# A change to a kernel

A Trainium2 kernel in raw Bass. Each change is traced through the code before it is run; then its result is given, and at the end why.

## The inputs

From the reference program:

~~~python
kernel_name = 'mk_flamingo_gated_d2_seqx_r4_6bc519'
~~~

The reference program's inputs, by name, type and shape:

~~~text
x: float32 [8, 512, 256]
ctx_1024: float32 [8, 512, 256]
fside_BxSx4_0: float32 [8, 512, 4]
g_xattn: float32 [2]
g_ffn: float32 [2]
L0_xattn_Wq: float32 [1024, 256]
L0_xattn_bq: float32 [1024]
L0_xattn_Wk: float32 [1024, 256]
L0_xattn_bk: float32 [1024]
L0_xattn_Wv: float32 [1024, 256]
L0_xattn_bv: float32 [1024]
L0_xattn_Wo: float32 [256, 1024]
L0_xattn_bo: float32 [256]
L0_xattn_Wg: float32 [16, 16]
L0_xattn_bg: float32 [16]
L0_ffn_in_proj_w: float32 [768, 256]
L0_ffn_in_proj_b: float32 [768]
L0_ffn_out_proj_w: float32 [256, 256]
L0_ffn_out_proj_b: float32 [256]
L0_ffn_ln1_g: float32 [256]
L0_ffn_ln1_b: float32 [256]
L0_ffn_ln2_g: float32 [256]
L0_ffn_ln2_b: float32 [256]
L0_ffn_wg: float32 [256, 8]
L0_ffn_w1: float32 [8, 256, 1024]
L0_ffn_b1: float32 [8, 1024]
L0_ffn_w2: float32 [8, 1024, 256]
L0_ffn_b2: float32 [8, 256]
L1_xattn_WQ: float32 [256, 256]
L1_xattn_bQ: float32 [256]
L1_xattn_WK: float32 [256, 256]
L1_xattn_bK: float32 [256]
L1_xattn_WV: float32 [256, 256]
L1_xattn_bV: float32 [256]
L1_xattn_Wl: float32 [256, 2048]
L1_xattn_bl: float32 [256]
L1_ffn_W_fc: float32 [1024, 256]
L1_ffn_W_proj: float32 [256, 1024]
~~~

## The kernel

This version passes the check below. Parts that the changes do not touch are left out, as marked.

~~~python
import math
from contextlib import ExitStack, contextmanager
import numpy as np
import concourse.bass as bass
from concourse import mybir
F32 = mybir.dt.float32
F16 = mybir.dt.float16
ALU = mybir.AluOpType
ACT = mybir.ActivationFunctionType
AXIS_X = mybir.AxisListType.X
P = 128
B, S, D = 8, 512, 256
C = D // P
T = B * S
H0, DK = 16, 64
PAIRS = H0 // 2
HG = H0 // 4
QB = S // P
NT = S // 32
KT = S // P
HM, DM = 4, 64
E, FF = 8, 1024
CAP = T // E
WAVE = 1000.0
TURN = 6.283185
ROUND = 12582912.0
WSCALE = 64.0
CLIP = 1e-6
EPS = 1e-5
MASKED = -1e30
SEP = 9
class Mark:
    def __init__(self, sem, value, order=0):
        self.sem, self.value, self.order = sem, value, order
def latest(marks):
    by_sem = {}
    for m in marks:
        if m is not None and (m.sem not in by_sem or by_sem[m.sem].order < m.order):
            by_sem[m.sem] = m
    return by_sem.values()
class Counter:
    def __init__(self, nc, name, table, prime=0):
        self.name, self.sem, self.table = name, nc.alloc_semaphore(name), table
        self.base, self.k, self.frames = prime, 0, []
        self.total = 0
    def enter(self, loop, i):
        per = self.table["per"].get((loop, self.name), 1)
        self.frames.append((loop, self.base, self.k, per, self.total))
        self.base, self.k = (self.base + self.k) + i * per if per else self.base + self.k, 0
    def leave(self, rounds):
        loop, base, k, _, _ = self.frames.pop()
        per = self.table["new_per"][(loop, self.name)] = self.k
        self.base, self.k = base, k + rounds * per
    def mark(self, ins, name=None, step=1):
        ins.then_inc(self.sem, step)
        self.k += step
        self.total += step
        if name is not None:
            self.table["new_names"][(self.name, name)] = self.k
        return Mark(self.sem, self.base + self.k, self.total)
    def now(self):
        return Mark(self.sem, self.base + self.k, self.total)
    def before(self, name):
        per, entered = self.frames[-1][3:]
        k = self.table["names"].get((self.name, name), 1) - per
        return Mark(self.sem, self.base + k, entered + k)
class Engine:
    def __init__(self, nc, name, eng, table, prime):
        self.e = eng
        self.count = Counter(nc, name, table, prime)
        if prime:
            eng.sem_inc(self.count.sem, prime)
    def wait(self, *marks):
        for m in latest(marks):
            self.e.wait_ge(m.sem, m.value)
    def __call__(self, ins_of, *marks, name=None):
        self.wait(*marks)
        return self.count.mark(ins_of(self.e), name)
def build(nc, table, io):
    o = io.__getitem__
    PRIME = 1200
# ... lines 82 to 85 left out
    dmas = {}
    def dma_counter(name):
        if name not in dmas:
            dmas[name] = Counter(nc, "dma_" + name, table)
            assert not loops, name
        return dmas[name]
    loops = []
    @contextmanager
    def loop(name, n):
        with nc.Fori(0, n) as i:
            loops.append(name)
            every = [pe.count, act.count, dve.count, pool.count, *dmas.values()]
            for c in every:
                c.enter(name, i)
            yield i
            for c in every:
                c.leave(n)
            loops.pop()
    def load(name, dst, src, *marks, eng=None):
        q = eng or nc.sync
        for m in latest(marks):
            q.wait_ge(m.sem, m.value)
        return dma_counter(name).mark(q.dma_start(dst, src), step=16)
    for name in ("const", "wx", "x", "xres", "ctx", "x1out", "z", "w1", "w2", "b1", "wb", "x1in", "ctx1", "out"):
        dma_counter(name)
    def barrier():
        nc.all_engine_barrier()
    def sb(ctx, name, shape, dt=F32):
        return ctx.enter_context(nc.sbuf_tensor(name, shape, dt))
    x1_dram = nc.dram_tensor("x1_scratch", (B, C, P, S), F32, kind="Internal").ap()
    with ExitStack() as top:
        bank = [top.enter_context(nc.psum_tensor(f"bank{i}", [P, 512], F32)) for i in range(8)]
        ident = sb(top, "ident", [P, P])
# ... lines 119 to 123 left out
        def col(name, c=0):
            k = COLS.index((name, c))
            return cols[:, k:k + 1]
        load("const", ident[:, :], o("ident"))
        load("const", cols[:, :], o("cols"))
        c_in = load("const", gates[:, :], o("gates").partition_broadcast(P))
# ... lines 130 to 133 left out
        TX0, TX1, TF0, TF1 = (tanh_g[:, i:i + 1] for i in range(4))
        def matmul(out, pairs, *marks, name=None):
            pe.wait(*marks)
            for n, (lhsT, rhs) in enumerate(pairs):
                last = nc.tensor.matmul(out, lhsT, rhs, start=(n == 0), stop=(n == len(pairs) - 1))
            return pe.count.mark(last, name)
        def interleave(*streams):
            left = list(streams)
            while left:
                for pair in list(left):
                    for _ in range(pair[1]):
                        if next(pair[0], left) is left:
                            left.remove(pair)
                            break
        def layernorm(src, dst, sq, std, mean_ps, var_ps, ready, free, scale=None, shift=None,
                      shaped=lambda a: a):
            out = []
            for _ in layernorm_steps(src, dst, sq, std, mean_ps, var_ps, ready, free, scale, shift, shaped, out):
                pass
            return out
        def layernorm_steps(src, dst, sq, std, mean_ps, var_ps, ready, free, scale=None, shift=None,
                            shaped=lambda a: a, out=None):
            m_mean = matmul(mean_ps, [(ones_mean[:, :], src(c)) for c in range(C)], *ready, *free)
            yield
            m_sq = []
            for c in range(C):
                m_c = dve(lambda e: e.tensor_tensor(shaped(dst(c)), src(c), shaped(mean_ps), ALU.subtract), m_mean)
                m_sq.append(act(lambda e: e.activation(sq[:, c, :], dst(c), ACT.Square), m_c))
            yield
            m_var = matmul(var_ps, [(ones_mean[:, :], sq[:, c, :]) for c in range(C)], m_sq[-1])
            m_std = act(lambda e: e.activation(std[:, :], var_ps, ACT.Sqrt, bias=eps_col[:, 0:1]), m_var)
            yield
            m_r = dve(lambda e: e.reciprocal(std[:, :], std[:, :]), m_std)
            for c in range(C):
                m = dve(lambda e: e.tensor_tensor(dst(c), dst(c), std[:, :], ALU.mult), m_r)
                if scale is not None:
                    m = dve(lambda e: e.tensor_scalar(dst(c), dst(c), scale(c), shift(c), ALU.mult, ALU.add), m)
                out.append(m)
            yield
        with ExitStack() as ctx:
# ... lines 174 to 189 left out
            xres = sb(ctx, "xres", [P, C, S])
# ... lines 191 to 242 left out
            def load_next(b):
                load("x", xin[:, :, :], o("xT")[bass.ds(b, 1)].rearrange("o c p s -> p (o c) s"))
                load("x", box[:, :], o("boxT")[bass.ds(b, 1)].rearrange("o k s -> (o k) s"))
                load("ctx", cin[:, :, :], o("ctxT")[bass.ds(b, 1)].rearrange("o c p s -> p (o c) s"))
            def keys(banks):
                for i in range(PAIRS):
                    k = banks[i % 2]
                    m = matmul(bank[k][:, :], [(wk[:, c, i * P:(i + 1) * P], cin[:, c, :]) for c in range(C)],
                               dmas["ctx"].now(), bank_free[k])
                    bank_free[k] = act(lambda e: e.activation(kT[:, i, :], bank[k][:, :], ACT.Identity,
                                                              bias=col("bk", i)), m)
                    yield
            def values_by_key(banks):
                for i in range(2 * KT):
                    kt, n, k = i // 2, i % 2, banks[i % 2]
                    m = matmul(bank[k][:, :], [(cin[:, c, kt * P:(kt + 1) * P], wv[:, c, n * 512:(n + 1) * 512])
                                               for c in range(C)], dmas["ctx"].now(), bank_free[k])
                    bank_free[k] = act(lambda e: e.activation(vv[:, kt, n * 512:(n + 1) * 512], bank[k][:, :],
                                                              ACT.Copy), m)
                    yield
            def queries(banks, heads_read):
                m_xn = []
                yield from layernorm_steps(lambda c: xin[:, c, :], lambda c: xn[:, c, :], lnsq, std,
                                           bank[banks[0]][:, :], bank[banks[1]][:, :], [dmas["x"].now()],
                                           [bank_free[k] for k in banks], out=m_xn)
                for i in range(PAIRS):
                    k = banks[i % 2]
                    m = matmul(bank[k][:, :], [(wq[:, c, i * P:(i + 1) * P], xn[:, c, :]) for c in range(C)],
                               *m_xn, bank_free[k])
                    bank_free[k] = dve(lambda e: e.tensor_scalar(qT[:, i, :], bank[k][:, :], col("bq", i),
                                                                 DK ** -0.5, ALU.add, ALU.mult), m, *heads_read)
                    yield
# ... lines 275 to 286 left out
                def clip(j0):
                    for j in range(j0, j0 + 4):
                        m = act(lambda e: e.activation(feat32[:, j, 0, :], rb, ACT.Abs, bias=cen_b[:, 0, j:j + 1]))
                        m = dve(lambda e: e.tensor_scalar(feat32[:, j, 0, :], feat32[:, j, 0, :],
                                                          cen_b[:, 1, j:j + 1], 1e-3, ALU.mult, ALU.max), m)
                    return m
                def wrap(j0, m):
                    quad = slice(j0, j0 + 4)
                    m = dve(lambda e: e.tensor_scalar(feat32[:, quad, 0, :], feat32[:, quad, 0, :],
                                                      col("pix_freq"), None, ALU.mult), m)
                    m = dve(lambda e: e.tensor_scalar(feat32[:, quad, 1, :], feat32[:, quad, 0, :],
                                                      ROUND, -ROUND, ALU.add, ALU.add), m)
                    return dve(lambda e: e.tensor_tensor(feat32[:, quad, 0, :], feat32[:, quad, 0, :],
                                                         feat32[:, quad, 1, :], ALU.subtract), m)
# ... lines 301 to 375 left out
            def block_diagonals(g, q, *marks):
                s = g % 2
                act.wait(*marks)
                for h in range(2):
                    rows = slice(64 * h, 64 * h + 64)
                    src = qT[rows, 2 * g:2 * g + 2, bass.ds(q * P, P)].rearrange("p a (j i) -> p a j i", i=32)
                    act(lambda e: e.activation(qbd[rows, s, :, :, 32 * h:32 * h + 32], src, ACT.Copy))
                for h in range(4):
                    rows = slice(32 * h, 32 * h + 32)
                    src = sepA[rows, g, bass.ds(q * P, P)].rearrange("p (j i) -> p j i", i=32)
                    m = act(lambda e: e.activation(abd[rows, s, :, 32 * h:32 * h + 32], src, ACT.Copy))
                return m
            def transition(done, b):
                read = []
                last = project_out(done, read) if done is not None else iter(())
                next(last, None)
                interleave((features(b, [4, 5]), 2), (keys([2, 3]), 1), (last, 1), (values_by_key([4, 5]), 1),
                           (queries([6, 7], read), 1))
                block_diagonals(0, 0, dve.count.now())
                if done is not None:
                    m = dmas["x1out"].now()
                    nc.sync.wait_ge(m.sem, m.value)
                barrier()
            def attention_tiles():
                with loop("qblock", QB) as q:
                    NTILE = HG * QB
# ... lines 402 to 406 left out
                    def finish_tile(t):
                        s = t % 2
                        free = m_TR[t - 2] if t >= 2 else pe.count.before(f"tr{t + 14}")
                        m_stt[t] = dve(lambda e: e.scalar_tensor_tensor(
                            pb[:, s, :], Gb[s][:, :], CLIP * WSCALE, eb[:, s, :], ALU.max, ALU.mult,
                            accum_out=small[:, s, 0:1]), m_G[t], m_exp[t], free, name=f"stt{t}")
                        m = dve(lambda e: e.reciprocal(small[:, s, 1:2], small[:, s, 0:1]), m_stt[t])
                        m_P[t] = dve(lambda e: e.tensor_scalar(pb[:, s, :], pb[:, s, :], small[:, s, 1:2], None,
                                                               ALU.mult), m, name=f"P{t}")
# ... lines 416 to 490 left out
            def attention():
                attention_tiles()
                barrier()
            def tiles_of(b, more):
                load("xres", xres[:, :, :], o("xT")[bass.ds(b, 1)].rearrange("o c p s -> p (o c) s"))
                if more:
                    load_next(b + 1)
                attention()
# ... lines 499 to 506 left out
            nc.sync.wait_ge(dmas["x1out"].now().sem, dmas["x1out"].now().value)
            barrier()
        with ExitStack() as outer:
# ... lines 510 to 520 left out
                sq = sb(ctx, "sq", [P, C, 512])
# ... lines 522 to 632 left out
            with ExitStack() as ctx:
# ... lines 634 to 638 left out
                NTT = T // P
# ... lines 640 to 646 left out
                dve(lambda e: e.memset(ones[:, :], 1.0))
                nc.sync.wait_ge(m_w.sem, m_w.value)
                barrier()
                with loop("logits", B) as b:
                    for c in range(C):
                        m = dve(lambda e: e.tensor_copy(ys[:, c, :], y1T[:, c, bass.ds(b * S, S)]),
                                pe.count.before("lg"), name="ys")
                    pe.wait(m, dve.count.before("lgc"))
                    for t in range(KT):
                        for c in range(C):
# ... lines 657 to 663 left out
                def chain(ins_of):
                    return dve(ins_of, dve.count.now())
# ... lines 666 to 675 left out
                m = act(lambda e: e.activation(wrk[:, :, :], wrk[:, :, :], ACT.Exp), m_hot)
                dve.wait(m)
                chain(lambda e: e.tensor_reduce(top1[:, :, 0], wrk[:, :, :], AXIS_X, ALU.add))
                chain(lambda e: e.reciprocal(top1[:, :, 0], top1[:, :, 0]))
                flat = "p t e -> p (t e)"
                m_in = matmul(bank[0][:, 0:NTT * E], [(tri[:, :], hot[:, :, :].rearrange(flat))], m_hot)
                m_tot = matmul(bank[1][:, 0:NTT * E], [(ones[:, :], hot[:, :, :].rearrange(flat))])
                dve.wait(m_tot)
                chain(lambda e: e.memset(pre[0][:, 0:1, :], 0.0))
                chain(lambda e: e.tensor_copy(pre[0][:, 1:NTT, :].rearrange(flat), bank[1][:, 0:(NTT - 1) * E]))
# ... lines 686 to 699 left out
            with ExitStack() as ctx:
                w1q = sb(ctx, "w1q", [P, C, D])
                w1k = sb(ctx, "w1k", [P, C, D])
                w1v = sb(ctx, "w1v", [P, C, D])
                wl8 = sb(ctx, "wl8", [P, 8, C, D])
                wfc = sb(ctx, "wfc", [P, C, FF])
                wpr = sb(ctx, "wpr", [P, FF // P, D])
                esel = sb(ctx, "esel", [E, E, P])
                xb = sb(ctx, "xb", [P, C, S])
                cb = sb(ctx, "cb", [P, C, S])
                cs = sb(ctx, "cs", [P, KT, E])
                cT = sb(ctx, "cT", [E, S])
                ye = sb(ctx, "ye", [P, 2, C, S])
                r = sb(ctx, "r", [P, C, S])
                yn = sb(ctx, "yn", [P, C, S])
                sq = sb(ctx, "sq2", [P, C, S])
                std = sb(ctx, "std2", [P, S])
                q1 = sb(ctx, "q1", [P, C, S])
                k1 = sb(ctx, "k1", [P, C, S])
                v1 = sb(ctx, "v1", [P, KT, D])
                p1 = sb(ctx, "p1", [P, 2, S])
                st1 = sb(ctx, "st1", [P, 2, 4])
                pT1 = sb(ctx, "pT1", [P, KT, S])
                hb = sb(ctx, "hb", [P, FF // P, S])
                tf5 = sb(ctx, "tf5", [P, 1])
                for dst, src in ((w1q, "L1q"), (w1k, "L1k"), (w1v, "L1v"), (wfc, "wfcT"), (wpr, "wprT")):
                    load("wb", dst[:, :, :], o(src).rearrange("(c p) n -> p c n", p=P))
                load("wb", wl8[:, :, :, :], o("wlT").rearrange("(h c p) n -> p h c n", p=P, c=C))
                m_w = load("wb", esel[:, :, :], o("esel"))
                nc.sync.wait_ge(m_w.sem, m_w.value)
                barrier()
                for h in range(1, 8):
                    dve(lambda e: e.tensor_tensor(wl8[:, 0], wl8[:, 0], wl8[:, h], ALU.add), dve.count.now())
                dve(lambda e: e.tensor_scalar(tf5[:, :], TF1, 0.2, None, ALU.mult))
                wls = wl8[:, 0]
                with loop("layer1", B) as b:
                    barrier()
                    x_in = load("x1in", xb[:, :, :], x1_dram[bass.ds(b, 1)].rearrange("o c p s -> p (o c) s"))
                    c_in = load("ctx1", cb[:, :, :], o("ctxT")[bass.ds(b, 1)].rearrange("o c p s -> p (o c) s"))
                    m = dve(lambda e: e.tensor_copy(cs[:, :, :], coef[:, bass.ds(b * KT, KT), :]))
                    pe.wait(m)
                    for t in range(KT):
                        last = nc.tensor.transpose(bank[0][0:E, t * P:(t + 1) * P], cs[:, t, :], ident[:, :])
                    m = pe.count.mark(last)
                    m_cT = act(lambda e: e.activation(cT[:, :], bank[0][0:E, :], ACT.Copy), m)
                    acc = [bank[6], bank[7]]
                    pe.wait(m_cT)
                    for c in range(C):
                        nc.tensor.matmul(acc[c][:, :], b12[:, c * P:(c + 1) * P], cT[:, :], start=True, stop=False)
                    m_w, m_a = {}, {}
                    yv = [y1T[:, c, bass.ds(b * S, S)] for c in range(C)]
                    def weigh(x):
                        k = x % 2
                        m = matmul(bank[k][:, :], [(esel[:, x, :], cT[:, :])], m_w.get(x - 2), m_cT)
                        for c in range(C):
                            m_w[x] = dve(lambda e: e.tensor_tensor(ye[:, k, c, :], yv[c], bank[k][:, :], ALU.mult),
                                         m, m_a.get(x - 2))
                    weigh(0)
                    for x in range(E):
                        if x + 1 < E:
                            weigh(x + 1)
                        pe.wait(m_w[x])
                        for c in range(C):
                            for i in range(C):
                                last = nc.tensor.matmul(acc[c][:, :], w12[:, x, i, c * P:(c + 1) * P],
                                                        ye[:, x % 2, i, :], start=False,
                                                        stop=(x == E - 1 and i == C - 1))
                        m_a[x] = pe.count.mark(last)
                    for c in range(C):
                        m = dve(lambda e: e.tensor_tensor(r[:, c, :], yv[c], acc[c][:, :], ALU.add), m_a[E - 1])
                    m_y = layernorm(lambda c: r[:, c, :], lambda c: yn[:, c, :], sq, std, bank[0][:, :],
                                    bank[1][:, :], [m], [], lambda c: col("ln2_g", c), lambda c: col("ln2_b", c))
                    dve.wait(x_in)
                    for c in range(C):
                        m = dve(lambda e: e.scalar_tensor_tensor(xb[:, c, :], yn[:, c, :], TF0, xb[:, c, :],
                                                                 ALU.mult, ALU.add), m_y[c])
                    free = {}
                    for c in range(C):
                        mk = matmul(bank[2 + c][:, :], [(w1k[:, i, c * P:(c + 1) * P], cb[:, i, :])
                                                        for i in range(C)], c_in)
                        free[2 + c] = act(lambda e: e.activation(k1[:, c, :], bank[2 + c][:, :], ACT.Identity,
                                                                 bias=col("L1bk", c)), mk)
                    for kt in range(KT):
                        k = 4 + kt % 2
                        mv = matmul(bank[k][:, 0:D], [(cb[:, i, kt * P:(kt + 1) * P], w1v[:, i, :])
                                                      for i in range(C)], free.get(k))
                        free[k] = act(lambda e: e.activation(v1[:, kt, :], bank[k][:, 0:D], ACT.Copy), mv)
                    m_n = layernorm(lambda c: xb[:, c, :], lambda c: yn[:, c, :], sq, std, bank[0][:, :],
                                    bank[1][:, :], [m], [])
                    for c in range(C):
                        mq = matmul(bank[2 + c][:, :], [(w1q[:, i, c * P:(c + 1) * P], yn[:, i, :])
                                                        for i in range(C)], *m_n, free[2 + c])
                        m_q = dve(lambda e: e.tensor_scalar(q1[:, c, :], bank[2 + c][:, :], col("L1bq", c),
                                                            D ** -0.5, ALU.add, ALU.mult), mq)
                    m_S, m_e, m_tr, m_ev = {}, {}, {}, {}
                    for t in range(QB):
                        s = t % 2
                        m_S[t] = matmul(bank[s][:, :], [(q1[:, c, t * P:(t + 1) * P], k1[:, c, :])
                                                        for c in range(C)], m_q, m_e.get(t - 2))
                        m = dve(lambda e: e.tensor_reduce(st1[:, s, 0:1], bank[s][:, :], AXIS_X, ALU.max), m_S[t],
                                m_e.get(t - 2))
                        m = dve(lambda e: e.tensor_scalar(st1[:, s, 1:2], st1[:, s, 0:1], -1.0, None, ALU.mult), m)
                        m_e[t] = act(lambda e: e.activation(p1[:, s, :], bank[s][:, :], ACT.Exp,
                                                            bias=st1[:, s, 1:2], accum_out=st1[:, s, 2:3]),
                                     m, m_tr.get(t - 2))
                        m = dve(lambda e: e.reciprocal(st1[:, s, 3:4], st1[:, s, 2:3]), m_e[t])
                        m = dve(lambda e: e.tensor_scalar(p1[:, s, :], p1[:, s, :], st1[:, s, 3:4], None,
                                                          ALU.mult), m)
                        pe.wait(m, m_ev.get(t - 2), free.get(4 + s))
                        for kt in range(KT):
                            last = nc.tensor.transpose(bank[4 + s][:, kt * P:(kt + 1) * P],
                                                       p1[:, s, kt * P:(kt + 1) * P], ident[:, :])
                        m_tr[t] = pe.count.mark(last)
                        m_ev[t] = act(lambda e: e.activation(
                            pT1[:, :, t * P:(t + 1) * P],
                            bank[4 + s][:, :].rearrange("p (k i) -> p k i", k=KT), ACT.Copy), m_tr[t])
                    zT = sq
                    for c in range(C):
                        m = matmul(bank[6 + c][:, :], [(v1[:, kt, c * P:(c + 1) * P], pT1[:, kt, :])
                                                       for kt in range(KT)], m_ev[3])
                        m_zz = dve(lambda e: e.tensor_scalar(zT[:, c, :], bank[6 + c][:, :], col("L1bv", c), None,
                                                             ALU.add), m)
                    for c in range(C):
                        m = matmul(bank[c][:, :], [(wls[:, i, c * P:(c + 1) * P], zT[:, i, :])
                                                   for i in range(C)], m_zz)
                        m = dve(lambda e: e.tensor_scalar(yn[:, c, :], bank[c][:, :], col("L1bl", c), TX1,
                                                          ALU.add, ALU.mult), m)
                        m_x3 = dve(lambda e: e.tensor_tensor(xb[:, c, :], xb[:, c, :], yn[:, c, :], ALU.add), m)
                    m_n = layernorm(lambda c: xb[:, c, :], lambda c: yn[:, c, :], sq, std, bank[6][:, :],
                                    bank[7][:, :], [m_x3], [])
                    free = {}
                    m_h = []
                    for i in range(FF // P):
                        k = 2 + i % 2
                        m = matmul(bank[k][:, :], [(wfc[:, c, i * P:(i + 1) * P], yn[:, c, :]) for c in range(C)],
                                   *m_n, free.get(k))
                        m = free[k] = act(lambda e: e.activation(hb[:, i, :], bank[k][:, :], ACT.Relu), m)
                        m_h.append(dve(lambda e: e.tensor_tensor(hb[:, i, :], hb[:, i, :], hb[:, i, :],
                                                                 ALU.mult), m))
                    mem, cur, cnt = yn, r, sq
                    for c in range(C):
                        m = matmul(bank[4 + c][:, :], [(wpr[:, i, c * P:(c + 1) * P], hb[:, i, :])
                                                       for i in range(FF // P)], m_h[-1])
                        m_y = dve(lambda e: e.tensor_copy(cur[:, c, :], bank[4 + c][:, :]), m)
                        m = dve(lambda e: e.tensor_copy(mem[:, c, :], bank[4 + c][:, :]), m)
                    dve(lambda e: e.tensor_scalar(cnt[:, :, :], mem[:, :, :], 1.0, None, ALU.is_gt),
                        dve.count.now())
                    mv, cv, yv2, kv = (a[:, :, :].rearrange("p c s -> p (c s)") for a in (mem, cur, q1, cnt))
                    for _ in range(4):
                        dve(lambda e: e.scalar_tensor_tensor(yv2, mv, 0.9, cv, ALU.mult, ALU.add),
                            dve.count.now())
                        dve(lambda e: e.scalar_tensor_tensor(mv, mv, 1.0, yv2, ALU.is_gt, ALU.subtract,
                                                             reverse1=True), dve.count.now())
                        dve(lambda e: e.scalar_tensor_tensor(kv, mv, 1.0, kv, ALU.is_gt, ALU.add),
                            dve.count.now())
                    m = dve(lambda e: e.scalar_tensor_tensor(xb[:, :, :], cnt[:, :, :], tf5[:, 0:1], xb[:, :, :],
                                                             ALU.mult, ALU.add), dve.count.now())
                    out_m = load("out", o("out")[bass.ds(b, 1)].rearrange("o c p s -> p (o c) s"), xb[:, :, :], m)
                    nc.sync.wait_ge(out_m.sem, out_m.value)
                    barrier()
COLS = [(n, c) for n, k in (("bq", 8), ("bk", 8), ("bv", 8), ("bo", 2), ("b_in", 6), ("b_out", 2),
# ... lines 861 to 864 left out
def shape_constants():
# ... lines 866 to 868 left out
    const = {"ident": np.eye(P, dtype=f), "fold": (p[:, None] % 32 == p[None, :] % 32).astype(f),
             "tri": (p[:, None] <= p[None, :]).astype(f),
             "rank": np.tile(np.arange(E, 0, -1, dtype=f), (P, 1)),
             "mask": np.where(p[:, None] % 16 == p[None, :] % 16, 0.0, MASKED).astype(f)}
    esel = np.zeros((E, E, P), f)
    for e in range(E):
        esel[e, e, :] = 1.0
    const["esel"] = esel
# ... lines 877 to 879 left out
    col = {}
# ... lines 881 to 899 left out
def kernel(**inputs):
# ... lines 901 to 903 left out
    const, col = shape_constants()
    def chunks(a):
        return a.reshape(-1, P).T
    def features_first(a):
        return np.ascontiguousarray(a.transpose(0, 2, 1)).reshape(B, C, P, S)
# ... lines 909 to 947 left out
    def program(table):
        nc = bacc.Bacc("TRN2", target_bir_lowering=False, num_devices=1)
        io = {k: nc.dram_tensor("in_" + k, a.shape, mybir.dt.from_np(a.dtype), kind="ExternalInput").ap()
              for k, a in arrays.items()}
        io["out"] = nc.dram_tensor("out_0", (B, C, P, S), F32, kind="ExternalOutput").ap()
        build(nc, table, io)
        return nc
# ... lines 955 to 964 left out
~~~

## The check

Each version is built for the chip and then run in the instruction-level simulator with its race detector on. The run must end, and the outputs must be finite and agree with the reference within bounds. A version can fail by a data race, a semaphore race, a deadlock, NaN or inf, wrong values, a read of memory that it has not written, or a refusal by the build. The simulator fills memory that was never written with NaN and refuses most reads of bytes that still belong to an earlier tile.

## Change 1, to the kernel above

~~~diff
--- before.py
+++ after.py
@@ -106,7 +106,8 @@
         for m in latest(marks):
             q.wait_ge(m.sem, m.value)
         return dma_counter(name).mark(q.dma_start(dst, src), step=16)
-    for name in ("const", "wx", "x", "xres", "ctx", "x1out", "z", "w1", "w2", "b1", "wb", "x1in", "ctx1", "out"):
+    for name in ("const", "wx", "x", "xres", "ctx", "x1out", "z", "w1", "w2", "b1", "wb", "x1in0", "x1in1", "ctx10", "ctx11",
+                 "out"):
         dma_counter(name)
     def barrier():
         nc.all_engine_barrier()
@@ -701,48 +702,57 @@
                 w1q = sb(ctx, "w1q", [P, C, D])
                 w1k = sb(ctx, "w1k", [P, C, D])
                 w1v = sb(ctx, "w1v", [P, C, D])
-                wl8 = sb(ctx, "wl8", [P, 8, C, D])
+                wls = sb(ctx, "wls", [P, C, D])
                 wfc = sb(ctx, "wfc", [P, C, FF])
                 wpr = sb(ctx, "wpr", [P, FF // P, D])
-                esel = sb(ctx, "esel", [E, E, P])
-                xb = sb(ctx, "xb", [P, C, S])
-                cb = sb(ctx, "cb", [P, C, S])
-                cs = sb(ctx, "cs", [P, KT, E])
-                cT = sb(ctx, "cT", [E, S])
-                ye = sb(ctx, "ye", [P, 2, C, S])
-                r = sb(ctx, "r", [P, C, S])
-                yn = sb(ctx, "yn", [P, C, S])
-                sq = sb(ctx, "sq2", [P, C, S])
-                std = sb(ctx, "std2", [P, S])
-                q1 = sb(ctx, "q1", [P, C, S])
-                k1 = sb(ctx, "k1", [P, C, S])
-                v1 = sb(ctx, "v1", [P, KT, D])
-                p1 = sb(ctx, "p1", [P, 2, S])
-                st1 = sb(ctx, "st1", [P, 2, 4])
-                pT1 = sb(ctx, "pT1", [P, KT, S])
-                hb = sb(ctx, "hb", [P, FF // P, S])
                 tf5 = sb(ctx, "tf5", [P, 1])
+                tmp, cnt = (sb(ctx, name, [P, C * S]) for name in ("spike_tmp", "spike_cnt"))
+                def flat(a):
+                    return a[:, :, :].rearrange("p c s -> p (c s)")
+                class Stream:
+                    def __init__(self, n):
+                        self.n, self.bank = n, bank[4 * n:4 * n + 4]
+                        for name, shape in (("xb", [P, C, S]), ("cb", [P, C, S]), ("cs", [P, KT, E]),
+                                            ("cT", [E, S]), ("wide", [P, 4, S]), ("yn", [P, C, S]),
+                                            ("sq", [P, C, S]), ("std", [P, S]), ("q1", [P, C, S]),
+                                            ("k1", [P, C, S]), ("v1", [P, KT, D]), ("st1", [P, 2, 4]),
+                                            ("pT1", [P, KT, S]), ("x3", [P, C, S]), ("y", [P, C, S]),
+                                            ("mem", [P, C, S])):
+                            self.__dict__[name] = sb(ctx, f"{name}_{n}", shape)
+                        self.spikes_done = None
+                streams = [Stream(0), Stream(1)]
+                wl_in = streams[0].wide, streams[0].pT1
                 for dst, src in ((w1q, "L1q"), (w1k, "L1k"), (w1v, "L1v"), (wfc, "wfcT"), (wpr, "wprT")):
                     load("wb", dst[:, :, :], o(src).rearrange("(c p) n -> p c n", p=P))
-                load("wb", wl8[:, :, :, :], o("wlT").rearrange("(h c p) n -> p h c n", p=P, c=C))
-                m_w = load("wb", esel[:, :, :], o("esel"))
+                wl_dram = o("wlT").rearrange("(h c p) n -> p h c n", p=P, c=C)
+                wl8 = []
+                for i, part in enumerate(wl_in):
+                    v = part[:, :, :].rearrange("p h (c n) -> p h c n", c=C)
+                    load("wb", v, wl_dram[:, 4 * i:4 * i + 4])
+                    wl8 += [v[:, h] for h in range(4)]
                 nc.sync.wait_ge(m_w.sem, m_w.value)
                 barrier()
-                for h in range(1, 8):
-                    dve(lambda e: e.tensor_tensor(wl8[:, 0], wl8[:, 0], wl8[:, h], ALU.add), dve.count.now())
+                dve(lambda e: e.tensor_tensor(wls[:, :, :], wl8[0], wl8[1], ALU.add))
+                for h in range(2, 8):
+                    dve(lambda e: e.tensor_tensor(wls[:, :, :], wls[:, :, :], wl8[h], ALU.add), dve.count.now())
                 dve(lambda e: e.tensor_scalar(tf5[:, :], TF1, 0.2, None, ALU.mult))
-                wls = wl8[:, 0]
-                with loop("layer1", B) as b:
-                    barrier()
-                    x_in = load("x1in", xb[:, :, :], x1_dram[bass.ds(b, 1)].rearrange("o c p s -> p (o c) s"))
-                    c_in = load("ctx1", cb[:, :, :], o("ctxT")[bass.ds(b, 1)].rearrange("o c p s -> p (o c) s"))
+                barrier()
+                def layer1(st, b):
+                    xb, cb, cs, cT, yn, sq, std, q1, k1, v1, st1, pT1 = (
+                        st.xb, st.cb, st.cs, st.cT, st.yn, st.sq, st.std, st.q1, st.k1, st.v1, st.st1, st.pT1)
+                    bk, free = st.bank, [None] * 4
+                    x_in = load(f"x1in{st.n}", xb[:, :, :], x1_dram[bass.ds(b, 1)].rearrange("o c p s -> p (o c) s"))
+                    c_in = load(f"ctx1{st.n}", cb[:, :, :],
+                                o("ctxT")[bass.ds(b, 1)].rearrange("o c p s -> p (o c) s"))
                     m = dve(lambda e: e.tensor_copy(cs[:, :, :], coef[:, bass.ds(b * KT, KT), :]))
                     pe.wait(m)
                     for t in range(KT):
-                        last = nc.tensor.transpose(bank[0][0:E, t * P:(t + 1) * P], cs[:, t, :], ident[:, :])
+                        last = nc.tensor.transpose(bk[0][0:E, t * P:(t + 1) * P], cs[:, t, :], ident[:, :])
                     m = pe.count.mark(last)
-                    m_cT = act(lambda e: e.activation(cT[:, :], bank[0][0:E, :], ACT.Copy), m)
-                    acc = [bank[6], bank[7]]
+                    m_cT = act(lambda e: e.activation(cT[:, :], bk[0][0:E, :], ACT.Copy), m)
+                    yield
+                    acc = bk[2:4]
+                    ye = [st.wide[:, 0:2, :], st.wide[:, 2:4, :]]
                     pe.wait(m_cT)
                     for c in range(C):
                         nc.tensor.matmul(acc[c][:, :], b12[:, c * P:(c + 1) * P], cT[:, :], start=True, stop=False)
@@ -750,9 +760,9 @@
                     yv = [y1T[:, c, bass.ds(b * S, S)] for c in range(C)]
                     def weigh(x):
                         k = x % 2
-                        m = matmul(bank[k][:, :], [(esel[:, x, :], cT[:, :])], m_w.get(x - 2), m_cT)
+                        m = matmul(bk[k][:, :], [(ident[0:E, x:x + 1].to_broadcast([E, P]), cT[:, :])], m_w.get(x - 2), m_cT)
                         for c in range(C):
-                            m_w[x] = dve(lambda e: e.tensor_tensor(ye[:, k, c, :], yv[c], bank[k][:, :], ALU.mult),
+                            m_w[x] = dve(lambda e: e.tensor_tensor(ye[k][:, c, :], yv[c], bk[k][:, :], ALU.mult),
                                          m, m_a.get(x - 2))
                     weigh(0)
                     for x in range(E):
@@ -762,101 +772,172 @@
                         for c in range(C):
                             for i in range(C):
                                 last = nc.tensor.matmul(acc[c][:, :], w12[:, x, i, c * P:(c + 1) * P],
-                                                        ye[:, x % 2, i, :], start=False,
+                                                        ye[x % 2][:, i, :], start=False,
                                                         stop=(x == E - 1 and i == C - 1))
                         m_a[x] = pe.count.mark(last)
-                    for c in range(C):
-                        m = dve(lambda e: e.tensor_tensor(r[:, c, :], yv[c], acc[c][:, :], ALU.add), m_a[E - 1])
-                    m_y = layernorm(lambda c: r[:, c, :], lambda c: yn[:, c, :], sq, std, bank[0][:, :],
-                                    bank[1][:, :], [m], [], lambda c: col("ln2_g", c), lambda c: col("ln2_b", c))
+                        yield
+                    r = ye[0]
+                    for c in range(C):
+                        m = free[2 + c] = dve(lambda e: e.tensor_tensor(r[:, c, :], yv[c], acc[c][:, :], ALU.add),
+                                              m_a[E - 1])
+                    def context():
+                        for c in range(C):
+                            mk = matmul(bk[2 + c][:, :], [(w1k[:, i, c * P:(c + 1) * P], cb[:, i, :])
+                                                          for i in range(C)], c_in, free[2 + c])
+                            free[2 + c] = act(lambda e: e.activation(k1[:, c, :], bk[2 + c][:, :], ACT.Identity,
+                                                                     bias=col("L1bk", c)), mk)
+                            yield
+                        for kt in range(KT):
+                            k = 2 + kt % 2
+                            mv = matmul(bk[k][:, 0:D], [(cb[:, i, kt * P:(kt + 1) * P], w1v[:, i, :])
+                                                        for i in range(C)], free[k])
+                            free[k] = act(lambda e: e.activation(v1[:, kt, :], bk[k][:, 0:D], ACT.Copy), mv)
+                            yield
+                    context_part = context()
+                    m_y = []
+                    for _ in layernorm_steps(lambda c: r[:, c, :], lambda c: yn[:, c, :], sq, std, bk[0][:, :],
+                                             bk[1][:, :], [m], [m_w[E - 1]], lambda c: col("ln2_g", c),
+                                             lambda c: col("ln2_b", c), out=m_y):
+                        next(context_part, None)
+                        yield
                     dve.wait(x_in)
                     for c in range(C):
                         m = dve(lambda e: e.scalar_tensor_tensor(xb[:, c, :], yn[:, c, :], TF0, xb[:, c, :],
                                                                  ALU.mult, ALU.add), m_y[c])
-                    free = {}
-                    for c in range(C):
-                        mk = matmul(bank[2 + c][:, :], [(w1k[:, i, c * P:(c + 1) * P], cb[:, i, :])
-                                                        for i in range(C)], c_in)
-                        free[2 + c] = act(lambda e: e.activation(k1[:, c, :], bank[2 + c][:, :], ACT.Identity,
-                                                                 bias=col("L1bk", c)), mk)
-                    for kt in range(KT):
-                        k = 4 + kt % 2
-                        mv = matmul(bank[k][:, 0:D], [(cb[:, i, kt * P:(kt + 1) * P], w1v[:, i, :])
-                                                      for i in range(C)], free.get(k))
-                        free[k] = act(lambda e: e.activation(v1[:, kt, :], bank[k][:, 0:D], ACT.Copy), mv)
-                    m_n = layernorm(lambda c: xb[:, c, :], lambda c: yn[:, c, :], sq, std, bank[0][:, :],
-                                    bank[1][:, :], [m], [])
-                    for c in range(C):
-                        mq = matmul(bank[2 + c][:, :], [(w1q[:, i, c * P:(c + 1) * P], yn[:, i, :])
-                                                        for i in range(C)], *m_n, free[2 + c])
-                        m_q = dve(lambda e: e.tensor_scalar(q1[:, c, :], bank[2 + c][:, :], col("L1bq", c),
-                                                            D ** -0.5, ALU.add, ALU.mult), mq)
-                    m_S, m_e, m_tr, m_ev = {}, {}, {}, {}
-                    for t in range(QB):
+                    m_n = []
+                    for _ in layernorm_steps(lambda c: xb[:, c, :], lambda c: yn[:, c, :], sq, std, bk[0][:, :],
+                                             bk[1][:, :], [m], [], out=m_n):
+                        next(context_part, None)
+                        yield
+                    for _ in context_part:
+                        pass
+                    for c in range(C):
+                        mq = matmul(bk[c][:, :], [(w1q[:, i, c * P:(c + 1) * P], yn[:, i, :]) for i in range(C)],
+                                    *m_n)
+                        m_q = dve(lambda e: e.tensor_scalar(q1[:, c, :], bk[c][:, :], col("L1bq", c), D ** -0.5,
+                                                            ALU.add, ALU.mult), mq)
+                    m_v = act.count.now()
+                    yield
+                    m_S, m_e, m_tr, m_ev, m_p = {}, {}, {}, {}, {}
+                    p1 = cb
+                    def softmax(t):
                         s = t % 2
-                        m_S[t] = matmul(bank[s][:, :], [(q1[:, c, t * P:(t + 1) * P], k1[:, c, :])
-                                                        for c in range(C)], m_q, m_e.get(t - 2))
-                        m = dve(lambda e: e.tensor_reduce(st1[:, s, 0:1], bank[s][:, :], AXIS_X, ALU.max), m_S[t],
+                        m_S[t] = matmul(bk[s][:, :], [(q1[:, c, t * P:(t + 1) * P], k1[:, c, :])
+                                                      for c in range(C)], m_q, m_v, m_e.get(t - 2))
+                        m = dve(lambda e: e.tensor_reduce(st1[:, s, 0:1], bk[s][:, :], AXIS_X, ALU.max), m_S[t],
                                 m_e.get(t - 2))
                         m = dve(lambda e: e.tensor_scalar(st1[:, s, 1:2], st1[:, s, 0:1], -1.0, None, ALU.mult), m)
-                        m_e[t] = act(lambda e: e.activation(p1[:, s, :], bank[s][:, :], ACT.Exp,
+                        m_e[t] = act(lambda e: e.activation(p1[:, s, :], bk[s][:, :], ACT.Exp,
                                                             bias=st1[:, s, 1:2], accum_out=st1[:, s, 2:3]),
                                      m, m_tr.get(t - 2))
+                    def normalise(t):
+                        s = t % 2
                         m = dve(lambda e: e.reciprocal(st1[:, s, 3:4], st1[:, s, 2:3]), m_e[t])
-                        m = dve(lambda e: e.tensor_scalar(p1[:, s, :], p1[:, s, :], st1[:, s, 3:4], None,
-                                                          ALU.mult), m)
-                        pe.wait(m, m_ev.get(t - 2), free.get(4 + s))
+                        m_p[t] = dve(lambda e: e.tensor_scalar(p1[:, s, :], p1[:, s, :], st1[:, s, 3:4], None,
+                                                               ALU.mult), m)
+                    def turn(t):
+                        s = t % 2
+                        pe.wait(m_p[t], free[2 + s])
                         for kt in range(KT):
-                            last = nc.tensor.transpose(bank[4 + s][:, kt * P:(kt + 1) * P],
+                            last = nc.tensor.transpose(bk[2 + s][:, kt * P:(kt + 1) * P],
                                                        p1[:, s, kt * P:(kt + 1) * P], ident[:, :])
                         m_tr[t] = pe.count.mark(last)
-                        m_ev[t] = act(lambda e: e.activation(
+                        m_ev[t] = free[2 + s] = act(lambda e: e.activation(
                             pT1[:, :, t * P:(t + 1) * P],
-                            bank[4 + s][:, :].rearrange("p (k i) -> p k i", k=KT), ACT.Copy), m_tr[t])
+                            bk[2 + s][:, :].rearrange("p (k i) -> p k i", k=KT), ACT.Copy), m_tr[t])
+                    for t in range(QB):
+                        softmax(t)
+                        yield
+                        normalise(t)
+                        if t:
+                            turn(t - 1)
+                        yield
+                    turn(QB - 1)
+                    yield
                     zT = sq
                     for c in range(C):
-                        m = matmul(bank[6 + c][:, :], [(v1[:, kt, c * P:(c + 1) * P], pT1[:, kt, :])
-                                                       for kt in range(KT)], m_ev[3])
-                        m_zz = dve(lambda e: e.tensor_scalar(zT[:, c, :], bank[6 + c][:, :], col("L1bv", c), None,
+                        m = matmul(bk[c][:, :], [(v1[:, kt, c * P:(c + 1) * P], pT1[:, kt, :])
+                                                 for kt in range(KT)], m_ev[QB - 1], m_e[QB - 2 + c])
+                        m_zz = dve(lambda e: e.tensor_scalar(zT[:, c, :], bk[c][:, :], col("L1bv", c), None,
                                                              ALU.add), m)
-                    for c in range(C):
-                        m = matmul(bank[c][:, :], [(wls[:, i, c * P:(c + 1) * P], zT[:, i, :])
-                                                   for i in range(C)], m_zz)
-                        m = dve(lambda e: e.tensor_scalar(yn[:, c, :], bank[c][:, :], col("L1bl", c), TX1,
+                        yield
+                    x3 = st.x3
+                    for c in range(C):
+                        m = matmul(bk[2 + c][:, :], [(wls[:, i, c * P:(c + 1) * P], zT[:, i, :])
+                                                     for i in range(C)], m_zz, free[2 + c])
+                        m = dve(lambda e: e.tensor_scalar(yn[:, c, :], bk[2 + c][:, :], col("L1bl", c), TX1,
                                                           ALU.add, ALU.mult), m)
-                        m_x3 = dve(lambda e: e.tensor_tensor(xb[:, c, :], xb[:, c, :], yn[:, c, :], ALU.add), m)
-                    m_n = layernorm(lambda c: xb[:, c, :], lambda c: yn[:, c, :], sq, std, bank[6][:, :],
-                                    bank[7][:, :], [m_x3], [])
-                    free = {}
-                    m_h = []
+                        free[2 + c] = m
+                        m_x3 = dve(lambda e: e.tensor_tensor(x3[:, c, :], xb[:, c, :], yn[:, c, :], ALU.add), m,
+                                   st.spikes_done)
+                    yield
+                    m_n = []
+                    yield from layernorm_steps(lambda c: x3[:, c, :], lambda c: yn[:, c, :], sq, std, bk[0][:, :],
+                                               bk[1][:, :], [m_x3], [], out=m_n)
+                    hb, m_h, m_pr = st.wide, {}, {}
+                    def project(i):
+                        pe.wait(m_h[i], free[2], free[3])
+                        for c in range(C):
+                            last = nc.tensor.matmul(bk[2 + c][:, :], wpr[:, i, c * P:(c + 1) * P], hb[:, i % 4, :],
+                                                    start=(i == 0), stop=(i == FF // P - 1))
+                        m_pr[i] = pe.count.mark(last)
                     for i in range(FF // P):
-                        k = 2 + i % 2
-                        m = matmul(bank[k][:, :], [(wfc[:, c, i * P:(i + 1) * P], yn[:, c, :]) for c in range(C)],
-                                   *m_n, free.get(k))
-                        m = free[k] = act(lambda e: e.activation(hb[:, i, :], bank[k][:, :], ACT.Relu), m)
-                        m_h.append(dve(lambda e: e.tensor_tensor(hb[:, i, :], hb[:, i, :], hb[:, i, :],
-                                                                 ALU.mult), m))
-                    mem, cur, cnt = yn, r, sq
-                    for c in range(C):
-                        m = matmul(bank[4 + c][:, :], [(wpr[:, i, c * P:(c + 1) * P], hb[:, i, :])
-                                                       for i in range(FF // P)], m_h[-1])
-                        m_y = dve(lambda e: e.tensor_copy(cur[:, c, :], bank[4 + c][:, :]), m)
-                        m = dve(lambda e: e.tensor_copy(mem[:, c, :], bank[4 + c][:, :]), m)
-                    dve(lambda e: e.tensor_scalar(cnt[:, :, :], mem[:, :, :], 1.0, None, ALU.is_gt),
-                        dve.count.now())
-                    mv, cv, yv2, kv = (a[:, :, :].rearrange("p c s -> p (c s)") for a in (mem, cur, q1, cnt))
-                    for _ in range(4):
-                        dve(lambda e: e.scalar_tensor_tensor(yv2, mv, 0.9, cv, ALU.mult, ALU.add),
-                            dve.count.now())
-                        dve(lambda e: e.scalar_tensor_tensor(mv, mv, 1.0, yv2, ALU.is_gt, ALU.subtract,
-                                                             reverse1=True), dve.count.now())
-                        dve(lambda e: e.scalar_tensor_tensor(kv, mv, 1.0, kv, ALU.is_gt, ALU.add),
-                            dve.count.now())
-                    m = dve(lambda e: e.scalar_tensor_tensor(xb[:, :, :], cnt[:, :, :], tf5[:, 0:1], xb[:, :, :],
-                                                             ALU.mult, ALU.add), dve.count.now())
-                    out_m = load("out", o("out")[bass.ds(b, 1)].rearrange("o c p s -> p (o c) s"), xb[:, :, :], m)
-                    nc.sync.wait_ge(out_m.sem, out_m.value)
+                        k = i % 2
+                        m = matmul(bk[k][:, :], [(wfc[:, c, i * P:(i + 1) * P], yn[:, c, :]) for c in range(C)],
+                                   *m_n, m_h.get(i - 2))
+                        m = act(lambda e: e.activation(hb[:, i % 4, :], bk[k][:, :], ACT.Relu), m,
+                                m_pr.get(i - 4))
+                        m_h[i] = dve(lambda e: e.tensor_tensor(hb[:, i % 4, :], hb[:, i % 4, :], hb[:, i % 4, :],
+                                                               ALU.mult), m)
+                        if i:
+                            project(i - 1)
+                        yield
+                    project(FF // P - 1)
+                    for c in range(C):
+                        dve(lambda e: e.tensor_copy(st.y[:, c, :], bk[2 + c][:, :]), m_pr[FF // P - 1])
+                def spikes(st, b):
+                    y, mem = flat(st.y), flat(st.mem)
+                    now = dve.count.now
+                    dve(lambda e: e.tensor_scalar(cnt[:, :], y, 1.0, None, ALU.is_gt), now())
+                    for n in range(4):
+                        old = mem if n else y
+                        dve(lambda e: e.scalar_tensor_tensor(tmp[:, :], old, 0.9, y, ALU.mult, ALU.add), now())
+                        yield
+                        dve(lambda e: e.scalar_tensor_tensor(mem, old, 1.0, tmp[:, :], ALU.is_gt, ALU.subtract,
+                                                             reverse1=True), now())
+                        yield
+                        dve(lambda e: e.scalar_tensor_tensor(cnt[:, :], mem, 1.0, cnt[:, :], ALU.is_gt, ALU.add),
+                            now())
+                        yield
+                    m = dve(lambda e: e.scalar_tensor_tensor(flat(st.x3), cnt[:, :], tf5[:, 0:1], flat(st.x3),
+                                                             ALU.mult, ALU.add), now())
+                    st.spikes_done = load("out", o("out")[bass.ds(b, 1)].rearrange("o c p s -> p (o c) s"),
+                                          st.x3[:, :, :], m)
+                def both_spikes(done):
+                    for st in streams:
+                        yield from spikes(st, 2 * done + st.n)
+                def pair(n, done):
+                    a, b = (layer1(st, 2 * n + st.n) for st in streams)
+                    sp = both_spikes(done) if done is not None else iter(())
+                    for _ in range(LAG):
+                        next(a)
+                        next(sp, None)
+                    interleave((a, 1), (b, 1), (sp, 1))
+                    m = dmas["out"].now()
+                    if done is not None:
+                        nc.sync.wait_ge(m.sem, m.value)
+                    for st in streams:
+                        st.spikes_done = None
                     barrier()
+                pair(0, None)
+                with loop("layer1", B // 2 - 1) as n:
+                    pair(n + 1, n)
+                for _ in both_spikes(B // 2 - 1):
+                    pass
+                m = dmas["out"].now()
+                nc.sync.wait_ge(m.sem, m.value)
+                barrier()
+LAG = 8
 COLS = [(n, c) for n, k in (("bq", 8), ("bk", 8), ("bv", 8), ("bo", 2), ("b_in", 6), ("b_out", 2),
                             ("ln1_g", 2), ("ln1_b", 2), ("ln2_g", 2), ("ln2_b", 2), ("L1bq", 2), ("L1bk", 2),
                             ("L1bv", 2), ("L1bl", 2), ("pix_freq", 1), ("sep_freq", 1), ("phase1", 1),
~~~

### Trace

1. The diff in order.
 - Hunk 1: DMA counters `x1in` and `ctx1` become `x1in0`, `x1in1`, `ctx10`, `ctx11`. `wb` stays.
 - Hunk 2, buffers: `wl8` [P,8,C,D] and `esel` go; `wls`, `spike_tmp`, `spike_cnt` and two `Stream` sets arrive. Stream n owns banks 4n..4n+3.
 - Hunk 2, setup: head weights land in `streams[0].wide` and `streams[0].pT1`; the sum goes to `wls`; a second barrier follows it.
 - `layer1` becomes a generator. The selector is `ident[0:E, x:x+1].to_broadcast([E, P])`, and `ye` is a pair of halves of `wide`.
 - Context, layernorms, softmax, transposes and MLP are cut into steps; `p1` aliases `cb`, `hb` aliases `wide`.
 - Spikes move to `spikes`, run for the previous pair inside the next one, with the store from `x3`.
 - `pair(0, None)`, a loop of 3 trips, then a spike tail.

2. Names. The new counters made through `dma_counter` outside any loop are four, used as `f"x1in{st.n}"` and `f"ctx1{st.n}"` with n = 0, 1. All four strings are in the list, so the `assert not loops` inside the loop is not reached. `out` and `wb` are listed too.

3. Space. Per partition, a stream holds ten 4096-byte tensors (xb, cb, yn, sq, q1, k1, v1, x3, y, mem), cs 128, cT 2048, wide 8192, std 2048, st1 32, pT1 8192: 61600 bytes, twice 123200. Weights are 2048 + 6144 + 8192 + 8192, the spike pair 8192, tf5 a few bytes: about 32.8 KB. The growth over the old block is roughly 38 KiB. `y1T` and `w12` add about 32 KiB and 16 KiB if fp32. With the small tensors this lands near 208.5 KB against about 212,800 bytes. The outer allocations are left out, so the exact total cannot be formed; the printed part does not exceed the limit.

4. Selector. Does the broadcast column give the same matrix as `esel[:, x, :]`? `esel[e, e, :] = 1`, so row x is all ones and other rows zero. Column x of `ident` over 8 partitions is 1 at partition x, repeated P times by step 0. Both give [E, P] with contraction over 8 rows. Partitions come from dim 0 as before. Values agree.

5. Setup loads and their wait. The old text had `m_w = load("wb", esel[:, :, :], o("esel"))` and then `nc.sync.wait_ge(m_w.sem, m_w.value)`. `esel` was the last `wb` load, so the mark covered all 7 loads of this block, which add 112 to the count. The new text has five unassigned loads for w1q, w1k, w1v, wfc, wpr, then in `for i, part in enumerate(wl_in)` the line `load("wb", v, wl_dram[:, 4 * i:4 * i + 4])`, whose return value is dropped. Again 7 loads, 112 on `dma_wb` from this block. What does `m_w` name at `nc.sync.wait_ge(m_w.sem, m_w.value)`? No line of this block assigns it before the wait. The `m_w, m_a = {}, {}` is now inside `layer1`, a separate function scope.

6. Does Python refuse it? The logits block has the same line `nc.sync.wait_ge(m_w.sem, m_w.value)` in `build`'s scope, so `m_w` was bound there to a `Mark` by a line left out. It survives leaving the `with`. So no NameError: the wait is for a load issued before the logits loop. Its mark was fixed at that time and cannot include increments recorded later by these seven loads, whichever counter it uses. Sync already waited for that value once, so the wait passes at once.

7. Does the barrier cover it? `barrier()` is `nc.all_engine_barrier()`, which joins the engines. Completion of these sync DMAs is seen only through a semaphore; the Trainium skill's DMA page states that the data has landed only once the full increment has arrived, and that issuing is not completion. Sync reaches the barrier after issuing the loads, with transfers outstanding.

8. First reader. Right after the barrier, `dve(lambda e: e.tensor_tensor(wls[:, :, :], wl8[0], wl8[1], ALU.add))` carries no marks. It reads heads 0 and 1 from `streams[0].wide`, which the sixth load writes. The following adds wait only for `dve.count.now()`; heads 4..7 lie in `pT1`, written by the seventh load. None waits on `dma_wb`. A later search of `layer1`: marks used are x_in (`x1in`), c_in (`ctx1`), `st.spikes_done` (`out`), and engine counters. `w1k`, `w1v`, `w1q`, `wfc`, `wpr` are also read by PE with no `wb` wait. The second barrier, after the adds, does not wait for DMA either. Sync's later waits are on `out` only. So the two head-weight writes are unordered against the DVE adds that read them, and the write of `wide` also against its later writer (DVE `ye`).

9. Could same-queue order help, for example x_in waited after `wb` on the sync queue? The DVE add precedes any such wait. So it does not order that add after its loads.

10. Remaining places. Two streams on disjoint banks: stream 0 uses 0..3, stream 1 uses 4..7; no sharing. `cb` as `p1`: written by Exp after `m_S[t]`, which waits `m_v`, the ACT count after k1 and v1 evictions; all cb reads by PE precede. `wide` as `hb`: `ye` reads ended before `m_a[7]`, and r before its layernorm results. Accumulators bk[2..3]: context waits `free[2 + c]`, set by the r adds.

11. Spikes. They take 13 steps... corrected: 4 rounds of 3 yields make 12 per stream, and stream 0's store is issued on the resume after the twelfth. LAG uses 8, so both streams end near round 17, while the x3 write comes after over 25 layer steps; `st.spikes_done` is then set and waited. `y` is overwritten later still, on the same DVE whose spike chain waits count by count. The `out` wait before the barrier covers the loop edge; in the first pair it has no stores to cover.

12. Weighing. The decisive item is the stale `m_w`: the first DVE add reads `wide` while the DMA into it has nothing ordering it, on every schedule. A read of unwritten bytes or wrong sums could be its consequence, but with the race detector on the unordered pair should be reported first. Space is the only other open item and shows no printed excess. The forecast is a data race.

Verdict before the run: it fails with a data race (chance of passing: 4 in 100).

### Result

The version read memory that it had not written, or went out of bounds.

~~~text
RuntimeError: Attempt to read data for sbuf tensor wide_0 (id: 90) accessed memory that's potentially conflicting with
  - pt (line 115, 
~~~

## Trying a fix

Steps 5 to 8 found this: `m_w` is stale, so the first add into `wls` reads `wide_0` (head weights) before its `wb` load lands, in bytes still held by the earlier tensor `pt`. The message is cut after "line 115,". The repair must bind `m_w` to the last of the seven loads.

~~~diff
--- before.py
+++ after.py
@@ -729,5 +729,5 @@
                 for i, part in enumerate(wl_in):
                     v = part[:, :, :].rearrange("p h (c n) -> p h c n", c=C)
-                    load("wb", v, wl_dram[:, 4 * i:4 * i + 4])
+                    m_w = load("wb", v, wl_dram[:, 4 * i:4 * i + 4])
                     wl8 += [v[:, h] for h in range(4)]
                 nc.sync.wait_ge(m_w.sem, m_w.value)
~~~

After the loop `m_w` is the mark of this block's seventh `wb` load, 112 above the count before the block. The sync queue waits for that full sum before the barrier, so all seven transfers have landed before DVE or PE reads them. No space or increment is added. A fault in the stream schedule could have been hidden, but the printed marks for banks, `cb`, `wide` and `x3` order their uses, so a pass is likely. Chance of passing: 88 in 100.

The patched version failed with a semaphore race.

~~~text
SemaphoreRace: DVE (I-7769) waits for semaphore $119 dma_out >= 16, which can be met by SP (I-7149) (incremented it to 16) and also by SP (I-7634) (incremented it to 32): on hardware the wait may pass after either.
~~~

### A second try, on top of the first

The first fault is gone: the run passes the setup and shows one it had hidden, which the trace missed in step 11. DVE (I-7769) waits for `dma_out` >= 16, likely stream 0's `st.spikes_done` before its `x3` write in the loop's first trip. Stream 0's store, SP (I-7149), raises the semaphore to 16; stream 1's, SP (I-7634), to 32. `both_spikes` issues both on the shared counter `out`, and nothing orders the second store's increments after the first store's or after the DVE wait. A DMA raises its semaphore in parts, so mixed parts could reach 16 while stream 0's store still reads `x3`. The change's `load("out", ...)` in `spikes` set this off. A counter per stream cures it, as `x1in0` and `x1in1` do; both waits before a barrier must then cover both counters.

~~~diff
--- before.py
+++ after.py
@@ -108,5 +108,5 @@
         return dma_counter(name).mark(q.dma_start(dst, src), step=16)
     for name in ("const", "wx", "x", "xres", "ctx", "x1out", "z", "w1", "w2", "b1", "wb", "x1in0", "x1in1", "ctx10", "ctx11",
-                 "out"):
+                 "out0", "out1"):
         dma_counter(name)
     def barrier():
@@ -912,5 +912,5 @@
                     m = dve(lambda e: e.scalar_tensor_tensor(flat(st.x3), cnt[:, :], tf5[:, 0:1], flat(st.x3),
                                                              ALU.mult, ALU.add), now())
-                    st.spikes_done = load("out", o("out")[bass.ds(b, 1)].rearrange("o c p s -> p (o c) s"),
+                    st.spikes_done = load(f"out{st.n}", o("out")[bass.ds(b, 1)].rearrange("o c p s -> p (o c) s"),
                                           st.x3[:, :, :], m)
                 def both_spikes(done):
@@ -924,8 +924,8 @@
                         next(sp, None)
                     interleave((a, 1), (b, 1), (sp, 1))
-                    m = dmas["out"].now()
-                    if done is not None:
-                        nc.sync.wait_ge(m.sem, m.value)
                     for st in streams:
+                        m = dmas[f"out{st.n}"].now()
+                        if done is not None:
+                            nc.sync.wait_ge(m.sem, m.value)
                         st.spikes_done = None
                     barrier()
@@ -935,6 +935,7 @@
                 for _ in both_spikes(B // 2 - 1):
                     pass
-                m = dmas["out"].now()
-                nc.sync.wait_ge(m.sem, m.value)
+                for st in streams:
+                    m = dmas[f"out{st.n}"].now()
+                    nc.sync.wait_ge(m.sem, m.value)
                 barrier()
 LAG = 8
~~~

Each stream's counter gains 16 per trip. Its next store comes after the sync wait and the barrier, so no increment can meet an earlier DVE wait in its place. The final waits cover all four stores of each counter, 64 apiece. One semaphore is added and no SBUF. A fault later in the layer loop may still be hidden, but the marks traced for banks and aliases are ordered, so a pass is likely. Chance of passing: 88 in 100.

The patched version passed the check.

The pass, in the simulator and not on a chip, confirms that binding `m_w` and splitting `out` suffice together; the split was not run alone. The patch cures both faults and gives up no overlap or part of the change. The first forecast's "the printed marks for banks, `cb`, `wide` and `x3` order their uses" was false for `x3`: its wait on the shared `dma_out` could be met by the other stream's store.

## Why change 1 failed

A wait orders a read after a load when its mark counts the load's increments or something ordered after them; the stale `m_w` counted neither. The original was covered by `m_w = load("wb", esel[:, :, :], o("esel"))`, the last load of its block, which the change removed; `barrier()` does not stand in for the DMA's semaphore. Which load the stale `m_w` stood for is in a line left out; the printed lines show that the new block does not assign it before the wait.

The second rule concerns a semaphore shared by two DMAs in flight. An increment that a wait did not count is safe when it is ordered after the wait or after the increments that the wait counted. Stream 1's store had neither order. The original stored once per trip, and sync waited for that store before the next trip. With `out0` and `out1`, a stream's next store again follows sync's wait and the barrier.

A chip could be harmed too (not run): the Trainium skill's DMA page says that only the full increment means that the data has landed, so the sums could use stale bytes, and that two DMAs in flight on one semaphore can let a wait pass early, so `x3` could be overwritten while its store still reads it.

The trace in hindsight. Steps 5 to 8 reached the first cause. One sentence of step 8 is false, without effect on it: sync's later waits are not on `out` only, since `load("out", ..., m)` also makes sync wait for a DVE mark before each store; none of these waits is on `dma_wb`. Step 12 went wrong: "with the race detector on the unordered pair should be reported first". That order was assumed. The check also refuses a read of bytes that still belong to an earlier tile, and that is what it reported; step 12 named the nearby "read of unwritten bytes" and wrong sums, and ranked both as mere consequences. Its "Space is the only other open item" was false too, since the shared `out` counter was open.

Step 11 closed too early: it took `st.spikes_done` as sufficient, without asking what else raises its semaphore. By the step's own count, stream 1's store is issued near round 17; stream 0's `x3` write comes on the 30th resume of `a`, round 22. An earlier issue does not show that either store has finished.

The sums of step 3 over the printed shapes and the seven loads of step 5 recount correctly; the total near 208.5 KB rests on lines left out.

To carry over. When a change removes or reorders the last load of a block, check that the mark waited on still counts every load whose data is read after the wait. If the unwaited destination is a freshly allocated tensor and the read can come before its load lands, weigh a refused read of an earlier tensor's bytes beside a race report. When a change puts two DMAs in flight on one counter, check whether either can meet the other's wait.
